# A change to a kernel

A Trainium2 kernel in raw Bass for eight cores. Each change is traced through the code before it is run; then its result is given, and at the end why.

## The inputs

From the reference program:

~~~python
kernel_name = 'mk_sandwich_d1_jaxref_1024_9f56c7'
def setup_inputs(seed: int = 0):
    np.random.seed(seed)
    _w = jnp.asarray
    def _L0_attn_setup():
        import jax, jax.numpy as jnp
        import numpy as np
        EPS = 1e-06
        def _phi(x):
            return jax.nn.elu(x) + 1.0
        key = jax.random.key(seed)
        k1, k2, k3, k4, k5 = jax.random.split(key, 5)
        B, S, H, Dh = (4, 4096, 16, 64)
        E = H * Dh
        query = jax.random.normal(k1, (B, S, E), dtype=jnp.float32)
        scale = 1.0 / np.sqrt(Dh)
        Wq = jax.random.normal(k2, (H, Dh, Dh), dtype=jnp.float32) * scale
        Wk = jax.random.normal(k3, (H, Dh, Dh), dtype=jnp.float32) * scale
        Wv = jax.random.normal(k4, (H, Dh, Dh), dtype=jnp.float32) * scale
        Wo = jax.random.normal(k5, (E, E), dtype=jnp.float32) * (1.0 / np.sqrt(E))
        return {'query': query, 'Wq': Wq, 'Wk': Wk, 'Wv': Wv, 'Wo': Wo}
    _L0_attn_in = _L0_attn_setup()
    def _L0_ffn_setup():
        import jax, jax.numpy as jnp
        import numpy as np
        D_MODEL = 1024
        key = jax.random.key(seed)
        k_x, k_w, k_a1, k_a2 = jax.random.split(key, 4)
        x = jax.random.normal(k_x, (4, 2048, D_MODEL), dtype=jnp.float32)
        weight = jax.random.normal(k_w, (D_MODEL, D_MODEL), dtype=jnp.float32) * 0.02
        aux_weight1 = jax.random.normal(k_a1, (D_MODEL, D_MODEL), dtype=jnp.float32) * 0.02
        aux_weight2 = jax.random.normal(k_a2, (D_MODEL, D_MODEL), dtype=jnp.float32) * 0.02
        bias = jnp.zeros((D_MODEL,), dtype=jnp.float32)
        return {'x': x, 'weight': weight, 'aux_weight1': aux_weight1, 'aux_weight2': aux_weight2, 'bias': bias}
    _L0_ffn_in = _L0_ffn_setup()
    _d = {
        "L0_attn_query": _L0_attn_in["query"],
        "L0_attn_Wq": _L0_attn_in["Wq"],
        "L0_attn_Wk": _L0_attn_in["Wk"],
        "L0_attn_Wv": _L0_attn_in["Wv"],
        "L0_attn_Wo": _L0_attn_in["Wo"],
        "L0_ffn_weight": _L0_ffn_in["weight"],
        "L0_ffn_aux_weight1": _L0_ffn_in["aux_weight1"],
        "L0_ffn_aux_weight2": _L0_ffn_in["aux_weight2"],
        "L0_ffn_bias": _L0_ffn_in["bias"],
    }
    _x0 = _d["L0_attn_query"]
    _d["L0_attn_query"] = jax.random.normal(jax.random.fold_in(jax.random.key(seed), 1), (16, 2048, 1024), dtype=_x0.dtype)
    del _x0
    return _d
~~~

## The kernel

This version passes the check below. Parts that the changes do not touch are left out, as marked.

~~~python
import numpy as np
import concourse.bass as bass
import concourse.mybir as mybir
from concourse.bass_utils import run_bass_kernel_spmd
from contextlib import ExitStack
F32 = mybir.dt.float32
BF16 = mybir.dt.bfloat16
AF = mybir.ActivationFunctionType
ALU = mybir.AluOpType
D = 1024
NCH = 8
NCORES = 8
SEQ_PER_CORE = 2
SEQLEN = 2048
NT = SEQLEN // 128
NG = SEQ_PER_CORE * NT
ROWS = SEQ_PER_CORE * SEQLEN
EPS_LN = 1e-5
EPS_ATTN = 1e-6
ALPHA = 0.125
B0 = 24
SLOTS = B0 + NG + 3
# ... lines 23 to 28 stand in the diff
    return T - 2 if B0 + 6 <= T < B0 + 10 else None
def q_at(T):
    s = T - B0
    if 11 <= T < 23:
# ... lines 33 to 36 left out
def den_at(T):
    s = T - B0
    if T == 17:
        return 0
    return s // 4 + 1 if s % 4 == 0 and 0 <= s <= 24 else None
def scale_at(T):
    s = T - B0
    if T in (21, 22):
        return 0, T - 21
    return (s // 4 + 1, s % 4 - 2) if 0 <= s < 28 and s % 4 >= 2 else None
def kv_at(T):
    s = T - B0
    if T < B0:
# ... lines 50 to 52 left out
def b_tile(T):
    return T - B0 if B0 <= T < B0 + NG else None
def b_tiles(T):
    s = T - B0
    if s == NG - 2:
        return [NG - 2, NG - 1]
    return [s] if 0 <= s < NG - 2 else []
def build_nc():
    nc = bass.Bass("TRN2", target_bir_lowering=False)
    x_d = nc.dram_tensor("x", [ROWS, D], F32, kind="ExternalInput").ap()
    wq_d = nc.dram_tensor("wq", [128, D], F32, kind="ExternalInput").ap()
    wk_d = nc.dram_tensor("wk", [128, D], F32, kind="ExternalInput").ap()
    wv_d = nc.dram_tensor("wv", [128, D], F32, kind="ExternalInput").ap()
    wo_d = nc.dram_tensor("wo", [D, D], F32, kind="ExternalInput").ap()
    wt_d = nc.dram_tensor("wt", [D, D], F32, kind="ExternalInput").ap()
    a1_d = nc.dram_tensor("a1", [D, D], F32, kind="ExternalInput").ap()
    a2_d = nc.dram_tensor("a2", [D, D], F32, kind="ExternalInput").ap()
    bias_d = nc.dram_tensor("bias", [1, D], F32, kind="ExternalInput").ap()
    eye_d = nc.dram_tensor("eye", [128, 128], F32, kind="ExternalInput").ap()
    y_d = nc.dram_tensor("y", [ROWS, D], F32, kind="ExternalOutput").ap()
    rden_d = nc.dram_tensor("rden_scratch", [NG // 4, 16, 512], BF16).ap()
    A = nc.alloc_sbuf_tensor
    wq_b = A("wq_b", [128, D], BF16)
    wk_b = A("wk_b", [128, D], BF16)
    wv_b = A("wv_b", [128, D], BF16)
    eye_f = A("eye_f", [128, 128], F32)
    eye_b = A("eye_b", [128, 128], BF16)
# ... lines 80 to 85 left out
    a2_b = big_aq[:, 0:NCH * D]
# ... lines 87 to 90 left out
    x1_b = [late[:, i * D:(i + 1) * D] for i in range(5)]
    t_b = [late[:, (5 + i) * D:(6 + i) * D] for i in range(2)]
    xn2_b = [big_aq[:, (14 + i) * D:(15 + i) * D] for i in range(2)]
    xn2t_b = [A(f"xn2t_b{i}", [128, D], BF16) for i in range(2)]
    xa_b = [first.bitcast(F32)[:, i * D:(i + 1) * D] for i in range(3)]
    xn_b = [first[:, (6 + i) * D:(7 + i) * D] for i in range(2)] + [A("xn_b2", [128, D], BF16)[:]]
    xb_b = [A(f"xb_b{i}", [128, D], F32) for i in range(3)]
# ... lines 98 to 101 left out
    rdbc_b = A("rdbc_b", [128, NCH * 512], BF16)
    junk_b = A("junk_b", [128, D], BF16)
    bias_b = xb_b[(NSTAGE + 1) % 3]
# ... lines 105 to 110 left out
    ones_b = A("ones_b", [128, 2], BF16)
    warm_s = A("warm_s", [128, 1], F32)
    pw_s = A("pw_s", [128, 1], F32)
    epsa_s = A("epsa_s", [128, 1], F32)
# ... lines 115 to 120 stand in the diff
    r1_s = [A(f"r1_s{i}", [128, 1], F32) for i in range(2)]
    ss_s = [A(f"ss_s{i}", [128, 4], F32) for i in range(2)]
    r2_s = [A(f"r2_s{i}", [128, 1], F32) for i in range(2)]
    r3_s = [A(f"r3_s{i}", [128, 1], F32) for i in range(2)]
    mb3_s = [A(f"mb3_s{i}", [128, 1], F32) for i in range(2)]
    r4_s = [A(f"r4_s{i}", [128, 1], F32) for i in range(2)]
    mb4_s = [A(f"mb4_s{i}", [128, 1], F32) for i in range(2)]
    PS_K = nc.alloc_psum_tensor("PS_K", [128, D], F32)
    PS_G = nc.alloc_psum_tensor("PS_G", [128, D], F32)
# ... lines 130 to 143 stand in the diff
    def rows(g):
        return slice(g * 128, (g + 1) * 128)
    with ExitStack() as st:
        def sem(name):
            return st.enter_context(nc.semaphore(name))
        s_xa = [sem(f"xa_loaded{i}") for i in range(3)]
# ... lines 150 to 157 stand in the diff
        g_const = sem("pool_const")
        g_s = sem("pool_small")
        g_xn = sem("pool_xn")
        g_w = sem("pool_weight_centred")
        g_r2 = sem("pool_r2")
# ... lines 163 to 181 stand in the diff
        a_rk = sem("act_relu_k")
        a_ex = sem("act_exp_k")
        a_rl = sem("act_relu_q")
        a_eq = sem("act_exp_q")
        a_gt = sem("act_gt")
        a_kvt = sem("act_kvt")
        a_kv = sem("act_kv_half")
        a_den = sem("act_den")
        a_s2 = sem("act_ss2")
        a_s3 = sem("act_ss3")
# ... lines 192 to 197 stand in the diff
        p_kvt = sem("pe_kvt")
        p_qp = sem("pe_q_piece")
        p_pp = sem("pe_p_piece")
        p_kv = sem("pe_kv_half")
        p_q = sem("pe_q")
        p_d = sem("pe_den")
        p_a = sem("pe_a")
        p_h = sem("pe_h")
        st.enter_context(nc.allow_low_precision(
            "deliberate bf16 matmul-operand casts; fp32 accumulation and elementwise math"))
        st.enter_context(nc.allow_non_contiguous_dma("broadcasts and small spreads"))
        block = st.enter_context(nc.Block())
        def xb_index(g):
            return NSTAGE + 2 + g
        def wait_xb(e, n):
            e.wait_ge(s_xb[n % 3], 16 * (n // 3 + 1))
# ... lines 214 to 216 left out
        def _(e):
            def load_first():
                e.dma_start(out=eye_f[:], in_=eye_d).then_inc(s_w["eye"], 16)
                e.dma_start(out=xb_b[0][:], in_=wk_d).then_inc(s_xb[0], 16)
            def stage(n):
                if n >= 3:
                    e.wait_ge(g_w, n - 2)
                elif n == 2:
                    e.wait_ge(v_w, 2)
                src, i = wt_d if n < NCH else wo_d, n + 1
                e.dma_start(out=xb_b[i % 3][:], in_=src[rows(n % NCH), :]).then_inc(s_xb[i % 3], 16)
            def load_bias():
                e.wait_ge(g_w, NSTAGE - 2)
                e.dma_start(out=bias_b[:], in_=bias_d.broadcast_to([128, D])
                            ).then_inc(s_xb[(NSTAGE + 1) % 3], 16)
            def load_b(g):
                n = xb_index(g)
                if g < 2:
                    e.wait_ge(g_w, NSTAGE - 1 + g)
                elif g == 2:
                    e.wait_ge(v_p, 2 * NCH)
# ... lines 238 to 257 stand in the diff
                    e.wait_ge(v_rd, b)
                e.dma_start(out=den_r[:], in_=den_s.rearrange("h (a b) -> h a b", b=64)
                            ).then_inc(s_den, 16)
            def keep(b):
# ... lines 262 to 270 stand in the diff
            for T in range(-1, SLOTS):
                s = T - B0
# ... lines 273 to 283 stand in the diff
                    load_bias()
                if T in (NSTAGE, NSTAGE + 1):
# ... lines 286 to 298 stand in the diff
        def _(e):
            n_small = [0]
            def small(inst):
                inst.then_inc(g_s, 1)
                n_small[0] += 1
            def settle():
                e.wait_ge(g_s, n_small[0])
            def load(name, dst, src):
                e.dma_start(out=dst, in_=src).then_inc(s_w[name], 16)
            def big(name, dst, src):
                load(name, dst.rearrange("p (c n) -> p c n", c=NCH),
                     src.rearrange("(c p) n -> p c n", p=128))
            def rstd(k, dst, var, scale):
                ve = ve_s[:, k:k + 1]
                small(e.tensor_scalar(ve, var, scale, float(EPS_LN), ALU.mult, ALU.add))
                settle()
                return e.tensor_tensor(dst, ve, pw_s[:], ALU.pow)
            def norm1(g):
                j = g % 2
                e.wait_ge(v_ag, g + 1)
                small(rstd(0, r1_s[j][:], ag_s[j][:, 1:2], 1.0))
                small(e.tensor_scalar(nm1_s[:, g:g + 1], ag_s[j][:, 0:1], -1.0, 0.0,
                                      ALU.mult, ALU.add))
                settle()
                wait_xa(e, g)
                if g >= 3:
                    e.wait_ge(p_g, g - 2)
                e.tensor_scalar(xn_b[g % 3], xa_b[g % 3], nm1_s[:, g:g + 1], r1_s[j][:],
# ... lines 327 to 334 stand in the diff
                e.tensor_scalar(chunk(dst, n % NCH, D), xb_b[(n + 1) % 3][:], nw_s[j][:], 1.0,
                                ALU.add, ALU.mult).then_inc(g_w, 1)
            def rstd4(g):
                j = g % 2
                e.wait_ge(a_s4, g + 1)
                if g >= 2:
                    e.wait_ge(v_y, g - 1)
                rstd(3, r4_s[j][:], ss_s[j][:, 3:4], 1.0 / D ** 3).then_inc(g_r4, 1)
            def shift4(g):
                j = g % 2
                e.wait_ge(g_r4, g + 1)
                small(e.tensor_scalar(mb4_s[j][:], ss_s[j][:, 2:3], r4_s[j][:], -1.0 / D,
                                      ALU.mult, ALU.mult))
                settle()
                e.wait_ge(a_s3, g + 1)
# ... lines 350 to 355 stand in the diff
                if g >= 2:
                    e.wait_ge(v_x1, g - 1)
                if g:
                    e.wait_ge(g_r2, g)
                rstd(1, r2_s[j][:], ss_s[j][:, 0:1], 1.0 / D).then_inc(g_r2, 1)
            def norm3(g):
                j = g % 2
                e.wait_ge(a_s3, g + 1)
                small(rstd(2, r3_s[j][:], ss_s[j][:, 1:2], 1.0 / D))
                settle()
                small(e.tensor_scalar(mb3_s[j][:], nm1_s[:, g:g + 1], r3_s[j][:], float(ALPHA),
# ... lines 367 to 381 stand in the diff
                s = T - B0
                if T < B0 and k_tile(T + 1) is not None:
# ... lines 384 to 394 stand in the diff
                for g in b_tiles(T)[:1]:
# ... lines 396 to 422 stand in the diff
                i.then_inc(p_k, 1)
                k_free[0] = (a_ex, g + 1)
            def gram(g):
                t = g % NT
                e.wait_ge(v_kf, g + 1)
                if g == NT:
                    e.wait_ge(v_gz, 1)
                for c in range(NCH):
                    for k in range(2):
                        hs = slice(c * 128 + 64 * k, c * 128 + 64 * (k + 1))
                        mm(PS_G[64 * k:64 * (k + 1), c * 64:(c + 1) * 64], kf_b[g % 2][:, hs],
                           xn_b[g % 3][:, hs], t == 0 and c == 0, t == NT - 1)
                for c in range(NCH):
                    i = mm(PS_G[:, 512 + c:513 + c], chunk(kf_b[g % 2], c), ones_b[:, 0:1],
                           t == 0 and c == 0, t == NT - 1)
                i.then_inc(p_g, 1)
# ... lines 439 to 445 stand in the diff
            def kv_t(seq):
                e.wait_ge(a_gt, seq + 1)
# ... lines 448 to 460 stand in the diff
                        e.wait_ge((a_kv, v_kv)[h], n)
                    mm(ps_kv[seq][:, h * 512:(h + 1) * 512], chunk(gt_b, c),
                       chunk(wo_b, c, D)[:, h * 512:(h + 1) * 512], True, True).then_inc(p_kv, 1)
            def q_half(i, h):
                if i == 0 and h == 0:
                    e.wait_ge(s_w["a1"], 16)
                    e.wait_ge(g_w, NCH)
                if i:
                    e.wait_ge(v_q, 2 * i - 1 + h)
                for k in range(NCH):
                    r = mm(PS_H[:, h * 512:(h + 1) * 512],
                           chunk(big_a1, k, D)[:, i * 128:(i + 1) * 128],
                           chunk(big_wt, k, D)[:, h * 512:(h + 1) * 512], k == 0, k == NCH - 1)
                r.then_inc(p_qp, 1)
            def p_half(i, h):
                if i == 0:
                    e.wait_ge(s_w["a2"], 16)
                    e.wait_ge(v_q, 2 * NCH)
                else:
                    e.wait_ge(v_p, 2 * i - 1 + h)
                for k in range(NCH):
                    r = mm(PS_H[:, h * 512:(h + 1) * 512],
                           chunk(q_b, k, D)[:, i * 128:(i + 1) * 128],
                           chunk(a2_b, k, D)[:, h * 512:(h + 1) * 512], k == 0, k == NCH - 1)
# ... lines 485 to 492 stand in the diff
                for c2 in range(2):
                    c = 2 * p + c2
                    r = mm(chunk(PS_K, c2, 512), chunk(wq_b, c),
                           xnt[:, c * SEQLEN + b * 512:c * SEQLEN + (b + 1) * 512], True, True)
                r.then_inc(p_q, 1)
                k_free[0] = (a_eq, i + 1)
            def den(b, s):
                e.wait_ge(v_qf, 4 * b + 4)
                e.wait_ge(v_gz, b // 4 + 1)
                if b == 0:
                    e.wait_ge(a_xt, NT)
                elif s < 3:
                    e.wait_ge(v_p, 2 * NCH)
                else:
                    e.wait_ge(a_t, s - 2)
                for c in range(NCH):
                    r = mm(ps_den(b), chunk(zblk_b, c, 16), chunk(qf_b[b % 3], c, 512),
                           c == 0, c == NCH - 1)
                r.then_inc(p_d, 1)
            def attend(g):
# ... lines 513 to 524 stand in the diff
                        r = mm(ps_att(g)[:, h * 512:(h + 1) * 512], qf_b[b % 3][:, lo:lo + 128],
# ... lines 526 to 534 stand in the diff
                        e.wait_ge(a_t, g - 1)
                    elif g == NG - 9:
# ... lines 537 to 558 stand in the diff
                if FIRST_Q <= T < FIRST_Q + NCH:
                    q_half(T - FIRST_Q, 0)
                if FIRST_P <= T < FIRST_P + NCH:
                    p_half(T - FIRST_P, 0)
                if T == 18 or s == 12:
# ... lines 564 to 581 stand in the diff
                    if k_tile(T) is not None:
                        k_feat(k_tile(T))
                    if last is not None:
                        gram(last)
                else:
                    if last is not None:
                        gram(last)
                    if k_tile(T) is not None:
                        k_feat(k_tile(T))
# ... lines 591 to 597 left out
        def _(e):
            def stats1(g):
                j = g % 2
                wait_xa(e, g)
                if g >= 2:
                    e.wait_ge(g_xn, g - 1)
                e.bn_stats(bn_s[j][:, 0:6], xa_b[g % 3][:, 0:512])
# ... lines 605 to 616 stand in the diff
                dst = chunk(qf_b[i // 4 % 3], i % 4, D)
                e.scalar_tensor_tensor(dst, exq_b[i % 2][:], 1.0, dst, ALU.min, ALU.add
                                       ).then_inc(v_qf, 1)
            def gram_out(seq):
                e.wait_ge(p_g, (seq + 1) * NT)
# ... lines 622 to 624 left out
                for k in range(2):
                    e.tensor_copy(
                        bass.AP(gblk_b, 64 * k * 1025, [[1024, 64], [128, NCH], [1, 64]]),
                        bass.AP(PS_G, 64 * k * 1024, [[1024, 64], [64, NCH], [1, 64]]))
                    i = e.tensor_copy(bass.AP(zblk_b, 64 * k * 128 + k, [[128, 64], [18, NCH]]),
                                      bass.AP(PS_G, 64 * k * 1024 + 512, [[1024, 64], [1, NCH]]))
                i.then_inc(v_gz, 1)
            def q_out(i, h):
                hs = slice(h * 512, (h + 1) * 512)
                e.wait_ge(p_qp, 2 * i + h + 1)
                e.tensor_copy(chunk(q_b, i, D)[:, hs], PS_H[:, hs]).then_inc(v_q, 1)
            def p_out(i, h):
                hs = slice(h * 512, (h + 1) * 512)
                e.wait_ge(p_pp, 2 * i + h + 1)
                if i == 0:
                    wait_xb(e, NSTAGE + 1)
                e.scalar_tensor_tensor(chunk(p_b, i, D)[:, hs], bias_b[:, hs], 1.0 / (ALPHA * D),
                                       PS_H[:, hs], ALU.mult, ALU.add).then_inc(v_p, 1)
            def kv_out(seq, c):
                e.wait_ge(p_kv, 2 * (seq * NCH + c) + 2)
                e.tensor_copy(chunk(kv_b[seq], c, D)[:, 512:1024], ps_kv[seq][:, 512:1024]
                              ).then_inc(v_kv, 1)
            def recip(b):
                e.wait_ge(s_den, 16 * (b + 1))
                if b:
                    e.wait_ge(s_rden, 16 * b)
                e.reciprocal(rden_r[:], den_r[:]).then_inc(v_rd, 1)
            def scale_q(b, half):
                e.wait_ge(s_rdbc, 32 * (b + 1))
                e.wait_ge(p_d, b + 1)
                for p in (2 * half, 2 * half + 1):
                    e.tensor_tensor(chunk(qf_b[b % 3], p, D), chunk(qf_b[b % 3], p, D),
                                    chunk(rdbc_b, p, D), ALU.mult).then_inc(v_q2, 1)
            def resid(g):
# ... lines 659 to 661 left out
                if g >= 5:
                    e.wait_ge(s_out[g % 5], 16 * (g // 5))
                e.scalar_tensor_tensor(x1_b[g % 5], ps_att(g)[:], r2_s[g % 2][:],
                                       xb_b[xb_index(g) % 3][:], ALU.mult, ALU.add
                                       ).then_inc(v_x1, 1)
            def finish(g):
                e.wait_ge(g_x1, g + 1)
# ... lines 669 to 674 stand in the diff
            e.wait_ge(s_w["eye"], 16)
            e.tensor_copy(eye_b[:], eye_f[:]).then_inc(v_w, 1)
            stats1(0)
            wait_xb(e, 0)
            e.tensor_copy(wk_b[:], xb_b[0][:]).then_inc(v_w, 1)
            e.wait_ge(v_const, 3)
            for T in range(SLOTS):
                s = T - B0
# ... lines 683 to 692 stand in the diff
                if FIRST_Q <= T < FIRST_Q + NCH:
                    q_out(T - FIRST_Q, 0)
                if FIRST_P <= T < FIRST_P + NCH:
# ... lines 696 to 705 stand in the diff
                    q_out(T - FIRST_Q, 1)
                if FIRST_P <= T < FIRST_P + NCH:
# ... lines 708 to 720 stand in the diff
                if len(q_at(T)) > 1:
                    qf(q_at(T)[1])
        @block.scalar
        def _(e):
            def load_a(g):
# ... lines 726 to 740 stand in the diff
                    e.wait_ge(*last_junk[0])
                return junk_b[:]
# ... lines 743 to 750 stand in the diff
                if n >= 2:
# ... lines 752 to 758 stand in the diff
                    e.wait_ge(p_g, g - 1)
                    e.wait_ge(v_kf, g - 1)
                e.activation(kf_b[g % 2][:], PS_K[:], AF.Relu).then_inc(a_rk, 1)
                e.activation(ex_b[g % 2][:], PS_K[:], AF.Exp).then_inc(a_ex, 1)
            def phi_q(i):
                b = i // 4
                e.wait_ge(p_q, i + 1)
                if b >= 3:
                    e.wait_ge(p_a, 4 * (b - 2))
                e.activation(chunk(qf_b[b % 3], i % 4, D), PS_K[:], AF.Relu).then_inc(a_rl, 1)
# ... lines 769 to 771 left out
            def gram_t_out(seq):
# ... lines 773 to 775 left out
                e.activation(gt_b[:], ps_gt[seq], AF.Copy).then_inc(a_gt, 1)
            def kv_t_out(seq):
                e.wait_ge(p_kvt, seq + 1)
                e.wait_ge(a_gt, seq + 1)
                e.activation(gt_b[:], ps_kv[seq][:], AF.Copy).then_inc(a_kvt, 1)
            def kv_out(seq, c):
                e.wait_ge(p_kv, 2 * (seq * NCH + c) + 1)
                if seq and c == 0:
                    e.wait_ge(p_g, NG)
                e.activation(chunk(kv_b[seq], c, D)[:, 0:512], ps_kv[seq][:, 0:512], AF.Copy
                             ).then_inc(a_kv, 1)
            def den_out(b):
# ... lines 788 to 790 left out
                e.activation(den_s[:], ps_den(b), AF.Identity, bias=epsa_s[0:16, :]
                             ).then_inc(a_den, 1)
            def tanh(g):
                j = g % 2
                e.wait_ge(p_h, g + 1)
                if g >= 2:
                    e.wait_ge(v_y, g - 1)
                e.activation(t_b[j], ps_ffn(g)[:], AF.Tanh, accum_out=ss_s[j][:, 2:3]).then_inc(a_t, 1)
            def square4(g):
                j = g % 2
                e.wait_ge(a_t, g + 1)
                if g >= 2:
                    e.wait_ge(g_r4, g - 1)
                e.activation(junk(), t_b[j], AF.Square, bias=ss_s[j][:, 2:3], scale=-float(D),
                             accum_out=ss_s[j][:, 3:4]).then_inc(a_s4, 1)
                last_junk[0] = (a_s4, g + 1)
            def square2(g):
# ... lines 808 to 811 left out
                e.activation(junk(), ps_att(g)[:], AF.Square, accum_out=ss_s[j][:, 0:1]
                             ).then_inc(a_s2, 1)
                last_junk[0] = (a_s2, g + 1)
            def square3(g):
                j = g % 2
                e.wait_ge(v_x1, g + 1)
                if g >= 2:
                    e.wait_ge(g_xn2, g - 1)
                e.activation(junk(), x1_b[g % 5], AF.Square, bias=nm1_s[:, g:g + 1],
                             accum_out=ss_s[j][:, 1:2]).then_inc(a_s3, 1)
                last_junk[0] = (a_s3, g + 1)
# ... lines 823 to 825 left out
            e.activation(warm_s[:], epsa_s[:], AF.Exp)
            for T in range(SLOTS):
                s = T - B0
# ... lines 829 to 838 stand in the diff
                if b_tile(T - 3) is not None and k_tile(T - 1) is None:
                    square4(s - 3)
                for g in b_tiles(T)[:1]:
                    square2(g)
                if b_tile(T - 3) is not None and k_tile(T - 1) is not None:
                    square4(s - 3)
                if den_at(T) is not None and T >= B0:
                    den_out(den_at(T))
                if T == 18 or s == 12:
                    kv_t_out(seq)
                if kvs[0] is not None:
# ... lines 850 to 856 stand in the diff
                for g in b_tiles(T)[:1]:
# ... lines 858 to 864 stand in the diff
                    phi_q(q_at(T)[1])
                if T == 17 or s == 11:
# ... lines 867 to 874 stand in the diff
    f32 = np.float32
    x = np.ascontiguousarray(np.asarray(L0_attn_query, dtype=f32))
    Wq = np.asarray(L0_attn_Wq, dtype=f32)
    Wk = np.asarray(L0_attn_Wk, dtype=f32)
    Wv = np.asarray(L0_attn_Wv, dtype=f32)
    wq = np.zeros((128, NCH, 128), dtype=f32)
    wk = np.zeros((128, NCH, 128), dtype=f32)
    wv = np.zeros((128, NCH, 128), dtype=f32)
    for c in range(NCH):
        for k in range(2):
            s = slice(64 * k, 64 * k + 64)
            wq[s, c, s] = Wq[2 * c + k]
            wk[s, c, s] = Wk[2 * c + k]
            wv[s, c, s] = Wv[2 * c + k]
    common = {
        "wq": wq.reshape(128, D),
        "wk": wk.reshape(128, D),
        "wv": wv.reshape(128, D),
# ... lines 893 to 895 left out
        "a2": np.ascontiguousarray(np.asarray(L0_ffn_aux_weight2, dtype=f32)),
# ... lines 897 to 914 left out
~~~

## The check

Each version is built for the chip and then run in the instruction-level simulator with its race detector on. The run must end, and the outputs must be finite and agree with the reference within bounds. A version can fail by a data race, a semaphore race, a deadlock, NaN or inf, wrong values, a read of memory that it has not written, or a refusal by the build. The simulator fills memory that was never written with NaN and refuses most reads of bytes that still belong to an earlier tile.

## Change 1, to the kernel above

~~~diff
--- before.py
+++ after.py
@@ -23,6 +23,7 @@
 FIRST_Q = 8
 FIRST_P = 16
 NSTAGE = 2 * NCH
+LOAD_LATE = 6
 def k_tile(T):
     if 0 <= T < B0 + 4:
         return T
@@ -115,6 +116,8 @@
     nm1_s = A("nm1_s", [128, NG], F32)
     bn_s = [A(f"bn_s{i}", [128, 12], F32) for i in range(2)]
     ag_s = [A(f"ag_s{i}", [128, 2], F32) for i in range(2)]
+    bnw_s = A("bnw_s", [128, 12], F32)
+    agw_s = [A(f"agw_s{i}", [128, 2], F32) for i in range(2)]
     sw_s = [A(f"sw_s{i}", [128, 1], F32) for i in range(2)]
     nw_s = [A(f"nw_s{i}", [128, 1], F32) for i in range(2)]
     ve_s = A("ve_s", [128, 4], F32)
@@ -130,14 +133,26 @@
     PS_A = nc.alloc_psum_tensor("PS_A", [128, D], F32)
     PS_H = nc.alloc_psum_tensor("PS_H", [128, D], F32)
     ps_t = [PS_A[:, i * 512:(i + 1) * 512].bitcast(BF16) for i in range(2)]
-    ps_gt = [ps_t[0], PS_G[:, 0:512].bitcast(BF16)]
+    ps_th = [PS_H[:, i * 512:(i + 1) * 512].bitcast(BF16) for i in range(2)]
+    ps_tg = PS_G[:, 0:512].bitcast(BF16)
+    ps_gt = [ps_t[0], ps_tg]
     ps_kv = [PS_A, PS_G]
     def ps_att(g):
         return PS_G if g > NT and g % 2 else PS_A
     def ps_ffn(g):
         return PS_K if g >= NG - 10 and g % 2 else PS_H
     def ps_den(b):
-        return (PS_A if b == 0 else PS_H)[0:16, 512:1024]
+        return PS_A[0:16, 512:1024] if b == 0 else PS_H[0:16, 0:512]
+    def ps_turn(g):
+        if g < NT:
+            return ps_t[g % 2]
+        if g < B0:
+            return ps_t[0]
+        return ps_th[1 if g == B0 else 0]
+    def ps_turn2(g):
+        if g < NT:
+            return ps_th[1]
+        return ps_tg if ps_att(g) is PS_G else ps_t[0]
     xnt3 = xnt.rearrange("p (c n) -> p c n", c=NCH)
     def chunk(buf, c, n=128):
         return buf[:, c * n:(c + 1) * n]
@@ -150,8 +165,7 @@
         s_xb = [sem(f"xb_loaded{i}") for i in range(3)]
         s_out = [sem(f"out_stored{i}") for i in range(5)]
         s_w = {n: sem(f"loaded_{n}") for n in ("eye", "wq", "wv", "a1", "a2")}
-        s_ta = [sem(f"xn_transposed{i}") for i in range(2)]
-        s_t2 = [sem(f"xn2_transposed{i}") for i in range(2)]
+        s_last = sem("last_half_stored")
         s_den = sem("den_spread")
         s_rden = sem("rden_stored")
         s_rdbc = sem("rden_broadcast")
@@ -163,19 +177,25 @@
         g_xn2 = sem("pool_xn2")
         g_r4 = sem("pool_r4")
         g_x1 = sem("pool_x1_shifted")
+        g_m4 = sem("pool_last_mean")
         v_const = sem("dve_const")
         v_w = sem("dve_eye_wk")
         v_bn = sem("dve_bn")
         v_ag = sem("dve_ag")
+        v_bw = sem("dve_weight_bn")
+        v_aw = sem("dve_weight_means")
         v_kf = sem("dve_kf")
         v_gz = sem("dve_gz")
         v_q = sem("dve_q_piece")
         v_p = sem("dve_p_piece")
         v_kv = sem("dve_kv_half")
+        v_t2 = sem("dve_xn2t")
         v_qf = sem("dve_qf")
         v_rd = sem("dve_rden")
         v_q2 = sem("dve_qf_scaled")
         v_x1 = sem("dve_x1")
+        v_c4 = sem("dve_last_centred")
+        v_yh = sem("dve_last_half")
         v_y = sem("dve_y")
         a_xt = sem("act_xnt")
         a_sw = sem("act_weight_sums")
@@ -192,6 +212,7 @@
         a_t = sem("act_tanh")
         a_s4 = sem("act_ss4")
         p_t1 = sem("pe_t1")
+        p_t2 = sem("pe_t2")
         p_k = sem("pe_k")
         p_g = sem("pe_g")
         p_gt = sem("pe_gt")
@@ -238,20 +259,6 @@
                 else:
                     e.wait_ge(v_x1, g - 2)
                 e.dma_start(out=xb_b[n % 3][:], in_=x_d[rows(g), :]).then_inc(s_xb[n % 3], 16)
-            def turn_a(g):
-                t = g % NT
-                e.wait_ge(g_xn, g + 1)
-                e.wait_ge(p_q, t // 4 * 4 + 4)
-                e.wait_ge(p_k, t + 1 if t < 2 else g - 1)
-                e.dma_start_transpose(out=xnt3[:, :, t * 128:(t + 1) * 128], in_=xn_b[g % 3]
-                                      ).then_inc(s_ta[g % 2], 16)
-            def turn2(g):
-                j = g % 2
-                e.wait_ge(g_xn2, g + 1)
-                if g >= 2:
-                    e.wait_ge(p_h, g - 1)
-                e.dma_start_transpose(out=xn2t_b[j].rearrange("p (c n) -> p c n", c=NCH),
-                                      in_=xn2_b[j]).then_inc(s_t2[j], 16)
             def spread(b):
                 e.wait_ge(a_den, b + 1)
                 if b:
@@ -262,9 +269,25 @@
                 e.wait_ge(v_rd, b + 1)
                 e.dma_start(out=rden_d[b].rearrange("h (a b) -> (h a) b", b=64), in_=rden_r[:]
                             ).then_inc(s_rden, 16)
+            def broadcast(b):
+                e.wait_ge(s_rden, 16 * (b + 1))
+                if b:
+                    e.wait_ge(v_q2, 4 * b)
+                src = rden_d[b].rearrange("(c two) n -> two c n", two=2)
+                for k in range(2):
+                    e.dma_start(
+                        out=rdbc_b[64 * k:64 * (k + 1), :].rearrange("p (c n) -> p c n", c=NCH),
+                        in_=src[k:k + 1].broadcast_to([64, NCH, 512])).then_inc(s_rdbc, 16)
             def store(g):
                 e.wait_ge(v_y, g + 1)
                 e.dma_start(out=y_d[rows(g), :], in_=x1_b[g % 5]).then_inc(s_out[g % 5], 16)
+            def store_last():
+                g = NG - 1
+                e.wait_ge(v_yh, 1)
+                e.dma_start(out=y_d[rows(g), 0:512], in_=x1_b[g % 5][:, 0:512]).then_inc(s_last, 16)
+                e.wait_ge(v_y, g + 1)
+                e.dma_start(out=y_d[rows(g), 512:1024], in_=x1_b[g % 5][:, 512:1024]
+                            ).then_inc(s_out[g % 5], 16)
             load_first()
             for n in range(3):
                 stage(n)
@@ -273,11 +296,6 @@
                 b = den_at(T - 1)
                 if b is not None:
                     keep(b)
-                for g in b_tiles(T - 1):
-                    turn2(g)
-                u = k_tile(T + 1)
-                if u is not None and u >= NT:
-                    turn_a(u)
                 if 3 <= T + 3 < NSTAGE:
                     stage(T + 3)
                 if T == NSTAGE - 2:
@@ -286,13 +304,18 @@
                     load_b(T - NSTAGE)
                 if T == B0 - 1:
                     load_b(2)
+                if b is not None:
+                    broadcast(b)
                 b = den_at(T)
                 if b is not None:
                     spread(b)
                 if s >= 0 and s + 3 < NG:
                     load_b(s + 3)
-                if b_tile(T - 3) is not None:
+                if s - 3 == NG - 1:
+                    store_last()
+                elif b_tile(T - 3) is not None:
                     store(s - 3)
+            e.wait_ge(s_last, 16)
             for i in range(5):
                 e.wait_ge(s_out[i], 16 * ((NG - i + 4) // 5))
         @block.gpsimd
@@ -327,8 +350,12 @@
                                 ALU.add, ALU.mult).then_inc(g_xn, 1)
             def centre(n):
                 j = n % 2
-                e.wait_ge(a_sw, n + 1)
-                small(e.tensor_scalar(nw_s[j][:], sw_s[j][:], -1.0 / D, 0.0, ALU.mult, ALU.add))
+                if n < NCH:
+                    e.wait_ge(v_aw, n + 1)
+                    small(e.tensor_scalar(nw_s[j][:], agw_s[j][:, 0:1], -1.0, 0.0, ALU.mult, ALU.add))
+                else:
+                    e.wait_ge(a_sw, n - NCH + 1)
+                    small(e.tensor_scalar(nw_s[j][:], sw_s[j][:], -1.0 / D, 0.0, ALU.mult, ALU.add))
                 settle()
                 wait_xb(e, n + 1)
                 dst = big_wt if n < NCH else wo_b
@@ -350,6 +377,11 @@
                 e.wait_ge(g_xn2, g + 1)
                 e.tensor_scalar(x1_b[g % 5], x1_b[g % 5], mb4_s[j][:], 1.0,
                                 ALU.add, ALU.mult).then_inc(g_x1, 1)
+            def mean4():
+                g = NG - 1
+                e.wait_ge(a_t, g + 1)
+                e.tensor_scalar(mb4_s[g % 2][:], ss_s[g % 2][:, 2:3], -1.0 / D, 0.0,
+                                ALU.mult, ALU.add).then_inc(g_m4, 1)
             def rstd2(g):
                 j = g % 2
                 e.wait_ge(a_s2, g + 1)
@@ -367,15 +399,12 @@
                                       ALU.mult, ALU.add))
                 settle()
                 if g >= 2:
-                    e.wait_ge(s_t2[j], 16 * (g // 2))
+                    e.wait_ge(p_t2, g - 1)
                 e.tensor_scalar(xn2_b[j], x1_b[g % 5], r3_s[j][:], mb3_s[j][:],
                                 ALU.mult, ALU.add).then_inc(g_xn2, 1)
             e.memset(pw_s[:], -0.5).then_inc(g_const, 1)
             e.memset(ones_b[:], 1.0).then_inc(g_const, 1)
             big("a1", big_a1, a1_d)
-            load("wq", wq_b[:], wq_d)
-            load("wv", wv_b[:], wv_d)
-            big("a2", a2_b, a2_d)
             e.wait_ge(g_const, 2)
             norm1(0)
             for T in range(SLOTS):
@@ -384,11 +413,19 @@
                     norm1(k_tile(T + 1))
                 if T < NSTAGE:
                     centre(T)
+                if T == LOAD_LATE:
+                    load("wq", wq_b[:], wq_d)
+                    big("a2", a2_b, a2_d)
+                    load("wv", wv_b[:], wv_d)
+                if s - 3 == NG - 1:
+                    mean4()
+                for g in b_tiles(T - 1)[1:]:
+                    norm3(g)
                 if b_tile(T - 3) is not None:
                     rstd4(s - 3)
                 for g in b_tiles(T)[:1]:
                     rstd2(g)
-                if b_tile(T - 3) is not None:
+                if b_tile(T - 3) is not None and s - 3 < NG - 1:
                     shift4(s - 3)
                 if T >= B0 and k_tile(T + 1) is not None:
                     norm1(k_tile(T + 1))
@@ -396,27 +433,54 @@
                     norm3(g)
                 for g in b_tiles(T)[1:]:
                     rstd2(g)
-                    norm3(g)
         @block.tensor
         def _(e):
             def mm(out, lhsT, rhs, start, stop):
                 return e.matmul(out, lhsT, rhs, start=start, stop=stop, skip_group_check=True)
             k_free = [None]
             def t1(g):
+                s = g - B0 if g < B0 + 4 else g + 2 - B0
                 e.wait_ge(g_xn, g + 1)
-                if g >= 2:
+                if g >= NT:
+                    e.wait_ge(a_xt, g)
+                elif g >= 2:
                     e.wait_ge(a_xt, g - 1)
+                if g == 18:
+                    e.wait_ge(a_gt, 1)
+                elif g == 19:
+                    e.wait_ge(a_kvt, 1)
+                elif 19 < g < B0:
+                    e.wait_ge(a_kv, 2 * (g - 19))
+                elif g >= B0:
+                    if s < 3:
+                        e.wait_ge(v_p, 2 * NCH)
+                    else:
+                        e.wait_ge(a_t, s - 2)
+                    if s == 1:
+                        e.wait_ge(a_den, 2)
+                    elif s and s % 4 == 0:
+                        e.wait_ge(a_den, s // 4 + 2)
                 for c in range(NCH):
-                    i = e.transpose(chunk(ps_t[g % 2], c), chunk(xn_b[g % 3], c), eye_b[:])
+                    i = e.transpose(chunk(ps_turn(g), c), chunk(xn_b[g % 3], c), eye_b[:])
                 i.then_inc(p_t1, 1)
+            def t2(g):
+                e.wait_ge(g_xn2, g + 1)
+                if g == 0:
+                    e.wait_ge(a_xt, B0 + 1)
+                if g < 2:
+                    e.wait_ge(v_p, 2 * NCH)
+                elif g < NT:
+                    e.wait_ge(a_t, g - 1)
+                for c in range(NCH):
+                    i = e.transpose(chunk(ps_turn2(g), c), chunk(xn2_b[g % 2], c), eye_b[:])
+                i.then_inc(p_t2, 1)
             def k_feat(g):
                 t = g % NT
-                if g < NT:
-                    e.wait_ge(a_xt, g + 1)
-                else:
-                    e.wait_ge(s_ta[g % 2], 16 * (t // 2 + 1))
+                e.wait_ge(a_xt, g + 1)
                 if g:
                     e.wait_ge(*k_free[0])
+                else:
+                    e.wait_ge(v_w, 2)
                 for c in range(NCH):
                     i = mm(chunk(PS_K, c), xnt[:, c * SEQLEN + t * 128:c * SEQLEN + (t + 1) * 128],
                            chunk(wk_b, c), True, True)
@@ -439,7 +503,7 @@
             def gram_t(seq):
                 e.wait_ge(v_gz, seq + 1)
                 if seq == 0:
-                    e.wait_ge(a_xt, NT)
+                    e.wait_ge(a_xt, NT + 2)
                 for c in range(NCH):
                     i = e.transpose(chunk(ps_gt[seq], c), chunk(gblk_b, c), eye_b[:])
                 i.then_inc(p_gt, 1)
@@ -448,13 +512,16 @@
                 if seq == 0:
                     e.wait_ge(s_w["wv"], 16)
                     e.wait_ge(a_den, 1)
+                    e.wait_ge(a_xt, NT + 3)
                 for c in range(NCH):
                     i = mm(chunk(ps_kv[seq], c), chunk(wv_b, c), chunk(gt_b, c), True, True)
                 i.then_inc(p_kvt, 1)
             def kv_piece(seq, c):
                 e.wait_ge(a_kvt, seq + 1)
-                if seq == 0 and c == 0:
-                    e.wait_ge(g_w, NSTAGE)
+                if seq == 0:
+                    e.wait_ge(a_xt, NT + 4 + c // 2)
+                    if c == 0:
+                        e.wait_ge(g_w, NSTAGE)
                 n = seq * NCH + c
                 for h in range(2):
                     if n:
@@ -485,8 +552,7 @@
                 r.then_inc(p_pp, 1)
             def q_step(i):
                 b, p = i % NT // 4, i % 4
-                if i < NT:
-                    e.wait_ge(a_xt, 4 * b + 4)
+                e.wait_ge(a_xt, i // 4 * 4 + 4)
                 if i == 0:
                     e.wait_ge(s_w["wq"], 16)
                 e.wait_ge(*k_free[0])
@@ -513,12 +579,15 @@
                 b, seq, t = g // 4, g // NT, g % NT
                 e.wait_ge(v_q2, 4 * b + 4)
                 if t == 0:
+                    e.wait_ge(a_xt, (B0, NG)[seq])
                     e.wait_ge(a_kv, NCH * (seq + 1))
                     e.wait_ge(v_kv, NCH * (seq + 1))
                 if g > NT + 1:
                     e.wait_ge(v_x1, g - 1)
                 elif g:
                     e.wait_ge(v_x1, g)
+                if g > NT + 1:
+                    e.wait_ge(v_t2, g - 1)
                 for h in range(2):
                     for c in range(NCH):
                         lo = c * 512 + t % 4 * 128
@@ -526,9 +595,13 @@
                                chunk(kv_b[seq], c, D)[:, h * 512:(h + 1) * 512],
                                c == 0, c == NCH - 1)
                 r.then_inc(p_a, 1)
-            def ffn_half(g, h, b):
+            def ffn_half(g, h, b, u):
                 if h == 0:
-                    e.wait_ge(s_t2[g % 2], 16 * (g // 2 + 1))
+                    e.wait_ge(v_t2, g + 1)
+                    if u is not None:
+                        e.wait_ge(a_xt, u + 1)
+                    if b is not None:
+                        e.wait_ge(a_den, b + 1)
                     if g == 0:
                         e.wait_ge(v_p, 2 * NCH)
                     elif g > NG - 9:
@@ -537,22 +610,22 @@
                         e.wait_ge(a_eq, NG)
                     else:
                         e.wait_ge(a_t, g)
-                elif b is not None:
-                    e.wait_ge(a_den, b + 1)
+                elif g + 1 < NT:
+                    e.wait_ge(v_t2, g + 2)
                 ps = ps_ffn(g)
                 for c in range(NCH):
                     r = mm(ps[:, h * 512:(h + 1) * 512], chunk(xn2t_b[g % 2], c),
                            chunk(p_b, c, D)[:, h * 512:(h + 1) * 512], c == 0, c == NCH - 1)
                 if h:
                     r.then_inc(p_h, 1)
-            e.wait_ge(v_w, 2)
+            e.wait_ge(v_w, 1)
             for T in range(SLOTS):
                 s = T - B0
                 last, b, steps = k_tile(T - 1), den_at(T), q_at(T)
                 seq, kvs = kv_at(T)
-                if T < NT:
+                if T < B0:
                     t1(T)
-                for g in b_tiles(T):
+                for g in b_tiles(T)[:1]:
                     attend(g)
                 if b is not None and T >= B0:
                     den(b, s)
@@ -564,18 +637,26 @@
                     kv_t(seq)
                 if kvs[0] is not None:
                     kv_piece(seq, kvs[0])
+                if T >= B0 and k_tile(T) is not None:
+                    t1(k_tile(T))
                 if steps:
                     q_step(steps[0])
+                if b_tile(T - 1) is not None and s - 1 < NT:
+                    t2(s - 1)
                 if FIRST_Q <= T < FIRST_Q + NCH:
                     q_half(T - FIRST_Q, 1)
                 if FIRST_P <= T < FIRST_P + NCH:
                     p_half(T - FIRST_P, 1)
                 if b_tile(T - 2) is not None:
-                    ffn_half(s - 2, 0, b)
+                    ffn_half(s - 2, 0, b, k_tile(T))
                 if kvs[1] is not None:
                     kv_piece(seq, kvs[1])
+                if b_tile(T - 1) is not None and s - 1 >= NT:
+                    t2(s - 1)
                 if b_tile(T - 2) is not None:
-                    ffn_half(s - 2, 1, b)
+                    ffn_half(s - 2, 1, b, k_tile(T))
+                for g in b_tiles(T)[1:]:
+                    attend(g)
                 if kvs[2] is not None:
                     kv_piece(seq, kvs[2])
                 if T < B0:
@@ -605,12 +686,28 @@
                 e.bn_stats(bn_s[j][:, 6:12], xa_b[g % 3][:, 512:1024]).then_inc(v_bn, 1)
                 e.wait_ge(v_bn, g + 1)
                 e.bn_aggr(ag_s[j][:], bn_s[j][:]).then_inc(v_ag, 1)
+            def weight_means(n):
+                j = n % 2
+                wait_xb(e, n + 1)
+                if n:
+                    e.wait_ge(v_aw, n)
+                e.bn_stats(bnw_s[:, 0:6], xb_b[(n + 1) % 3][:, 0:512])
+                e.bn_stats(bnw_s[:, 6:12], xb_b[(n + 1) % 3][:, 512:1024]).then_inc(v_bw, 1)
+                e.wait_ge(v_bw, n + 1)
+                if n >= 2:
+                    e.wait_ge(g_w, n - 1)
+                e.bn_aggr(agw_s[j][:], bnw_s[:]).then_inc(v_aw, 1)
             def kf(g):
                 j = g % 2
                 e.wait_ge(a_ex, g + 1)
                 e.wait_ge(a_rk, g + 1)
                 e.scalar_tensor_tensor(kf_b[j][:], ex_b[j][:], 1.0, kf_b[j][:], ALU.min, ALU.add
                                        ).then_inc(v_kf, 1)
+            def xn2t(g):
+                e.wait_ge(p_t2, g + 1)
+                if g >= 2:
+                    e.wait_ge(p_h, g - 1)
+                e.tensor_copy(xn2t_b[g % 2][:], ps_turn2(g)).then_inc(v_t2, 1)
             def qf(i):
                 e.wait_ge(a_eq, i + 1)
                 e.wait_ge(a_rl, i + 1)
@@ -669,6 +766,21 @@
                 e.wait_ge(g_r4, g + 1)
                 e.scalar_tensor_tensor(x1_b[g % 5], t_b[g % 2], r4_s[g % 2][:], x1_b[g % 5],
                                        ALU.mult, ALU.add).then_inc(v_y, 1)
+            def finish_last():
+                g = NG - 1
+                spare = (g + 1) % 5
+                e.wait_ge(g_m4, 1)
+                e.wait_ge(s_out[spare], 16 * ((g - 4) // 5 + 1))
+                e.tensor_scalar(x1_b[spare], t_b[g % 2], mb4_s[g % 2][:], 1.0, ALU.add, ALU.mult
+                                ).then_inc(v_c4, 1)
+                e.wait_ge(v_c4, 1)
+                e.wait_ge(g_r4, g + 1)
+                e.wait_ge(g_xn2, g + 1)
+                for h in range(2):
+                    hs = slice(h * 512, (h + 1) * 512)
+                    i = e.scalar_tensor_tensor(x1_b[g % 5][:, hs], x1_b[spare][:, hs], r4_s[g % 2][:],
+                                               x1_b[g % 5][:, hs], ALU.mult, ALU.add)
+                    i.then_inc((v_yh, v_y)[h], 1)
             e.memset(gblk_b[:], 0.0).then_inc(v_const, 1)
             e.memset(zblk_b[:], 0.0).then_inc(v_const, 1)
             e.memset(epsa_s[:], float(EPS_ATTN)).then_inc(v_const, 1)
@@ -683,10 +795,10 @@
                 seq, kvs = kv_at(T)
                 if T == 17 or s == 11:
                     gram_out(seq)
+                if k_tile(T + 1) is not None:
+                    stats1(k_tile(T + 1))
                 if T >= B0 and k_tile(T - 1) is not None:
                     kf(k_tile(T - 1))
-                if k_tile(T + 1) is not None:
-                    stats1(k_tile(T + 1))
                 b = den_at(T - 1)
                 if b is not None:
                     recip(b)
@@ -696,10 +808,14 @@
                     p_out(T - FIRST_P, 0)
                 if T < B0 and k_tile(T - 1) is not None:
                     kf(k_tile(T - 1))
+                if T < NCH:
+                    weight_means(T)
                 if kvs[0] is not None:
                     kv_out(seq, kvs[0])
                 if scale_at(T) is not None and scale_at(T)[1]:
                     scale_q(*scale_at(T))
+                if b_tile(T - 1) is not None and s - 1 < NT:
+                    xn2t(s - 1)
                 for g in b_tiles(T)[:1]:
                     resid(g)
                 if FIRST_Q <= T < FIRST_Q + NCH:
@@ -708,13 +824,17 @@
                     p_out(T - FIRST_P, 1)
                 if q_at(T):
                     qf(q_at(T)[0])
+                if b_tile(T - 1) is not None and s - 1 >= NT:
+                    xn2t(s - 1)
                 if kvs[1] is not None:
                     kv_out(seq, kvs[1])
                 if scale_at(T) is not None and not scale_at(T)[1]:
                     scale_q(*scale_at(T))
                 if kvs[2] is not None:
                     kv_out(seq, kvs[2])
-                if b_tile(T - 3) is not None:
+                if s - 3 == NG - 1:
+                    finish_last()
+                if b_tile(T - 3) is not None and s - 3 < NG - 1:
                     finish(s - 3)
                 for g in b_tiles(T)[1:]:
                     resid(g)
@@ -726,15 +846,6 @@
                 if g >= 3:
                     e.wait_ge(g_xn, g - 2)
                 e.dma_start(out=xa_b[g % 3], in_=x_d[rows(g), :]).then_inc(s_xa[g % 3], 16)
-            def broadcast(b):
-                e.wait_ge(s_rden, 16 * (b + 1))
-                if b:
-                    e.wait_ge(v_q2, 4 * b)
-                src = rden_d[b].rearrange("(c two) n -> two c n", two=2)
-                for k in range(2):
-                    e.dma_start(
-                        out=rdbc_b[64 * k:64 * (k + 1), :].rearrange("p (c n) -> p c n", c=NCH),
-                        in_=src[k:k + 1].broadcast_to([64, NCH, 512])).then_inc(s_rdbc, 16)
             last_junk = [None]
             def junk():
                 if last_junk[0]:
@@ -743,8 +854,11 @@
             def cache(g):
                 t = g % NT
                 e.wait_ge(p_t1, g + 1)
+                if g >= NT:
+                    e.wait_ge(p_q, t // 4 * 4 + 4)
+                    e.wait_ge(p_k, t + 1)
                 e.activation(xnt3[:, :, t * 128:(t + 1) * 128],
-                             ps_t[g % 2].rearrange("p (c n) -> p c n", c=NCH),
+                             ps_turn(g).rearrange("p (c n) -> p c n", c=NCH),
                              AF.Copy).then_inc(a_xt, 1)
             def weight_sums(n):
                 wait_xb(e, n + 1)
@@ -752,7 +866,7 @@
                     e.wait_ge(g_w, n - 1)
                 e.activation(junk(), xb_b[(n + 1) % 3][:], AF.Identity,
                              accum_out=sw_s[n % 2][:]).then_inc(a_sw, 1)
-                last_junk[0] = (a_sw, n + 1)
+                last_junk[0] = (a_sw, n - NCH + 1)
             def phi_k(g):
                 e.wait_ge(p_k, g + 1)
                 if g >= 2:
@@ -829,10 +943,12 @@
                 seq, kvs = kv_at(T)
                 if b_tile(T - 3) is not None:
                     tanh(s - 3)
+                for g in b_tiles(T - 1)[1:]:
+                    square3(g)
                 if k_tile(T - 1) is not None:
                     phi_k(k_tile(T - 1))
-                if T < NT:
-                    cache(T)
+                if k_tile(T) is not None:
+                    cache(k_tile(T))
                 u = k_tile(T)
                 if u is not None and u + 3 < NG:
                     load_a(u + 3)
@@ -850,7 +966,7 @@
                     kv_out(seq, kvs[0])
                 if q_at(T):
                     phi_q(q_at(T)[0])
-                if T < NSTAGE:
+                if NCH <= T < NSTAGE:
                     weight_sums(T)
                 if kvs[1] is not None:
                     kv_out(seq, kvs[1])
@@ -858,7 +974,6 @@
                     square3(g)
                 for g in b_tiles(T)[1:]:
                     square2(g)
-                    square3(g)
                 if kvs[2] is not None:
                     kv_out(seq, kvs[2])
                 if len(q_at(T)) > 1:
@@ -867,8 +982,6 @@
                     gram_t_out(seq)
                 if T == 17:
                     den_out(0)
-                if den_at(T - 1) is not None:
-                    broadcast(den_at(T - 1))
     return nc
 def kernel(L0_attn_query, L0_attn_Wq, L0_attn_Wk, L0_attn_Wv, L0_attn_Wo,
            L0_ffn_weight, L0_ffn_aux_weight1, L0_ffn_aux_weight2, L0_ffn_bias):
~~~

### Trace

1. The diff in order, without judgement.
 - Names: `LOAD_LATE`, `bnw_s`, `agw_s`, `ps_th` (two PS_H banks as BF16), `ps_tg`, `ps_turn`, `ps_turn2`. `ps_den` moves to PS_H bank 0 for b>0.
 - Semaphores: `s_ta` and `s_t2` go; `s_last, g_m4, v_bw, v_aw, v_t2, v_c4, v_yh, p_t2` come.
 - Sync: `turn_a` and `turn2` go; `broadcast` and `store_last` come.
 - Pool: `centre` takes DVE means for n<8; `mean4` is new; wq, a2 and wv load at T=6.
 - PE: `t1` runs for all 32 tiles, `t2` is new, with new waits in `k_feat`, `gram_t`, `kv_t`, `kv_piece`, `q_step`, `attend`, `ffn_half`. The first wait falls to `v_w` 1.
 - DVE: `weight_means`, `xn2t`, `finish_last`.
 - ACT: `cache` for all tiles, `weight_sums` only for n 8..15, `broadcast` removed, the last `square3` moved.

2. Is `wk_b` read too early with `e.wait_ge(v_w, 1)`? Increment 1 is the eye copy and increment 2 is the wk copy. `k_feat(0)` now has `e.wait_ge(v_w, 2)`, and it is the first reader of `wk_b`; `t1(0)` needs only `eye_b`. Ordered.

3. Weight means. For n=0 the second `bn_stats` makes `v_bw` 1, `bn_aggr` makes `v_aw` 1, and `centre(0)` waits `v_aw` 1. For n=2, `agw_s[0]` is rewritten after `g_w` 1, so `centre(0)` has read it. `bnw_s` is rewritten only after `v_aw` n. A stage buffer is refilled after `g_w` n-2, and that `centre` had waited for the means. For n=8, `weight_sums` makes `a_sw` 1 and `centre(8)` waits 8-8+1=1; the last is 8 against 8. `last_junk` carries n-NCH+1, which agrees.

4. PS_A bank 0 before B0. `t1(16)` waits `a_xt` 16 and `t1(17)` waits 17. `gram_t(0)` waits `a_xt` 18, so `cache(17)` has read. `t1(18)` waits `a_gt` 1, whose producer is last in ACT's slot 17 apart from `den_out(0)`. `kv_t(0)` waits `a_xt` 19; `t1(19)` waits `a_kvt` 1. `t1(20)` waits `a_kv` 2, `t1(23)` waits 8, and pieces 0,1 wait `a_xt` 20. The body of `kv_at` is left out, so the slot of each piece is not shown; two per slot from T=19 would agree with these waits. `attend(0)` waits `a_xt` 24.

5. PS_H after B0, first trips. At s=0, `den(1)` writes `PS_H[0:16, 0:512]`, bank 0, and `t1(24)` uses `ps_th[1]`, bank 1. They do not meet. ACT's slot 0 order is `phi_k(23)`, `cache(24)`, then `den_out(1)`; `t1(24)` has s=0, so it waits only `v_p` 16. No circle. At s=1, `t1(25)` takes bank 0 and waits `a_den` 2, which is `den_out(0)` and `den_out(1)`, both in earlier slots of ACT. That closes.

6. Later trips of `t1`. `k_tile` gives 24..27 at s=0..3 and, by `T - 2 if B0 + 6 <= T < B0 + 10`, 28..31 at s=6..9. `t1` computes s as `g + 2 - B0` for those: 6, 7, 8, 9, matching. For s=6, 7 and 9 neither `a_den` branch fires, and `a_t` 4, 5 and 7 come from `tanh(3)`, `tanh(4)`, `tanh(6)` at the head of ACT's slots 6, 7 and 9. Satisfied.

7. The remaining one is s=8, T=32, g=30. Here `elif s and s % 4 == 0` holds: `e.wait_ge(a_den, s // 4 + 2)` is `a_den` >= 4. Each `den_out` adds 1: b=0 at T=17, b=1 at s=0, b=2 at s=4, b=3 at s=8. So the value 4 needs `den_out(3)`, in ACT's slot T=32 itself. The wait is there because `den(3)` has just written bank 0, which `ps_turn(30)` reuses. Does ACT reach `den_out(3)` without `t1(30)`?

8. ACT's order in slot T=32 from the printed lines: `tanh(5)`; `phi_k(29)`, as `k_tile(31)` is 29; `if k_tile(T) is not None: cache(k_tile(T))`, which is `cache(30)`; `load_a` is skipped as 33 is not below 32; then the `square4` and `square2` calls; and only then `if den_at(T) is not None and T >= B0: den_out(den_at(T))`. `cache(30)` begins with `e.wait_ge(p_t1, 31)`. `p_t1` gains 1 per `t1` and tiles run 0..31 in order, so 31 needs `t1(30)`.
 The circle: PE stands in `t1(30)` at `a_den` >= 4 with the value 3; ACT stands in `cache(30)` at `p_t1` >= 31 with the value 30. Each wait stands in its own engine's program ahead of the instruction that would release the other. The Trainium skill's overview page says engines run their own streams and meet only through semaphores, so no other engine can supply either count: `a_den` is raised only by `den_out`, and `p_t1` only by `t1`.

9. Could another branch release it? PE's `den(3, 8)` comes before `t1(30)` and needs `v_qf` 16 and `a_t` 6; whether or not it runs, `den_out(3)` still lies behind `cache(30)`. The old code cached only at T<NT, so the ACT order was harmless there. The circle depends on no timing.

10. Other places, briefly. `t2(0)` waits `a_xt` 25 before taking bank 1 of PS_H from `cache(24)`; `t2(g)` for g>=2 waits `a_t` g-1. `ffn_half(g, 1)` waits `v_t2` g+2 before overwriting that bank. `xn2_b` is reused after `p_t2` g-1, and `xn2t_b` after `p_h` g-1. `broadcast` on Sync keeps its `s_rden` and `v_q2` waits. `xn2t` reads BF16 from PSUM into SBUF on DVE, which the Trainium skill's PSUM page allows at element alignment. In `finish_last` the spare is 32%5=2, last used by tile 27; `s_out[2]` is awaited at 16*6=96, and tiles 2..27 give six stores. `store_last` is followed by the `s_last` wait.

11. Weighing: no earlier fault follows from the printed lines up to s=7; the unseen part is the piece schedule of `kv_at`, which could only add another fault. The circle at T=32 between `t1(30)` and `cache(30)`/`den_out(3)` is certain on every schedule. The forecast is that the run stops there, with PE and ACT waiting on each other for ever.

Verdict before the run: it deadlocks (chance of passing: 3 in 100).

### Result

The version deadlocked.

~~~text
DeadlockException: Deadlock detected!
simulate(): machine quiescent with 5 timeline(s) still parked — deadlock:
  Core 0: ACT waits for PE, PE waits for ACT.
  Core 0: ACT is stuck at I-6587 (EventSemaphore, just before kernel.py:860): pe_t1 (Sem162) is 30 and must be >= 31. PE I-3654 (Matmult, kernel.py:464) would add 1, but comes 8 instructions after I-3646, where PE is stuck; 1 more instruction would add to it.
  Core 0: PE is stuck at I-3646 (EventSemaphore, just before kernel.py:464): act_den (Sem157) is 3 and must be >= 4. ACT I-6601 (Activation, kernel.py:905) would add 1, but comes 14 instructions after I-6587, where ACT is stuck; 4 more instructions would add to it.
  Core 0: PL is stuck at I-819 (EventSemaphore, just before kernel.py:336): act_ss4 (Sem161) is 5 and must be >= 6. ACT I-6598 (Activation, kernel.py:918) would add 1, but comes 11 instructions after I-6587, where ACT is stuck; 26 more instructions would add to it.
  Core 0: DVE is stuck at I-5655 (EventSemaphore, just before kernel.py:710): pe_t2 (Sem163) is 7 and must be >= 8. PE I-3668 (Matmult, kernel.py:475) would add 1, but comes 22 instructions after I-3646, where PE is stuck; 24 more instructions would add to it.
  Core 0: SP is stuck at I-137 (EventSemaphore, just before kernel.py:266): act_den (Sem157) is 3 and must be >= 4. ACT I-6601 (Activation, kernel.py:905) would add 1, but comes 14 instructions after I-6587, where ACT is stuck; 4 more instructions would add to it.
~~~

## Trying a fix

Steps 7 and 8 found this circle: PE at `act_den` 3 of 4 is `t1(30)`, and ACT at `pe_t1` 30 of 31 is `cache(30)`, with `den_out(3)` behind it. A repair must free tile 30 of bank 0; bank 1 serves, as for tile 24, if `t2(7)` waits for the cache.

~~~diff
--- before.py
+++ after.py
@@ -149,5 +149,5 @@
         if g < B0:
             return ps_t[0]
-        return ps_th[1 if g == B0 else 0]
+        return ps_th[1 if g in (B0, NG - 2) else 0]
     def ps_turn2(g):
         if g < NT:
@@ -459,6 +459,4 @@
                     if s == 1:
                         e.wait_ge(a_den, 2)
-                    elif s and s % 4 == 0:
-                        e.wait_ge(a_den, s // 4 + 2)
                 for c in range(NCH):
                     i = e.transpose(chunk(ps_turn(g), c), chunk(xn_b[g % 3], c), eye_b[:])
@@ -468,4 +466,6 @@
                 if g == 0:
                     e.wait_ge(a_xt, B0 + 1)
+                elif g == 7:
+                    e.wait_ge(a_xt, NG - 1)
                 if g < 2:
                     e.wait_ge(v_p, 2 * NCH)
~~~

`t1(30)` now needs only `a_t` 6, whose `tanh(5)` heads ACT's slot. Bank 1 is free: `ffn_half(5, 1)` awaited `v_t2` 7. `t2(7)` waits `a_xt` 31 before rewriting it, and what `cache(30)` waits for, `t1(30)` among it, is issued on PE ahead of `t2(7)`, so no new circle follows. `ffn_half(6, 0)` still protects bank 0 with `a_den` 4. The risk is a later fault in the new tail or in left-out lines, which the first stop hid. Chance of passing: 85 in 100.

The patched version passed the check.

The pass confirms that dropping the `a_den` wait of `t1(30)`, with tile 30 moved to bank 1 and `t2(7)` behind `cache(30)`, cures the circle; the patched version was not run on a chip. The change is kept whole, and no further order is put on `ffn_half(6, 0)`, which comes after `t2(7)`. The forecast's "needs only `a_t` 6" is false: `t1(30)` also waits `g_xn` 31 and `a_xt` 30. Its "A repair must free tile 30 of bank 0" is too strong: placing `den_out(3)` ahead of `cache(30)` in ACT's slot would also break this circle, since `den(3)` stands ahead of `t1(30)` on PE. That repair was not run. The feared later fault did not appear. No run tested the three hunks separately.

## Why change 1 failed

The rule comes from the code and the message: each engine stops at its first unmet wait, so two engines hang when each increment lies behind the other's wait. Before the change the tiles from 16 on were transposed by DMA in `turn_a`, so `t1` had no wait on `a_den`, and ACT had no `cache` ahead of `den_out` in the slots from 16 on. On a chip (not run) the same two semaphore waits could never be met, so it would hang too.

The trace in hindsight. The forecast was right, and steps 7 and 8 decided it, with the exact counts of the message. Step 8's claim that no other engine helps is borne out. Three statements are too broad, and none bears on the circle. Step 5 says that `t1(24)` "waits only `v_p` 16", but it also waits `g_xn` 25 and `a_xt` 24. Step 10 gives `t2` the wait `a_t` g-1 for every g>=2 and `ffn_half(g, 1)` the wait `v_t2` g+2 for every g, but the code has them only for g < NT and for g + 1 < NT, the tiles whose `t2` uses PS_H bank 1. Step 4 rested on the left-out body of `kv_at` and said so; the failing run got past those slots, to 30 transposed tiles, and the patched version passed. Step 11 calls that schedule the unseen part, but other lines are left out too, among them parts of `q_at`, `den_out` and `resid`.

To carry over. When a wait is added to an engine's program, for a shared PSUM bank or for any other reason, find the increment it needs. Then check whether the engine giving it must first pass a wait that is released, directly or through other engines, only by an instruction behind the new wait.
